# Start-up schedule of a fused attention and FFN block: order of the first batch's values, row selection, first-layer matmuls and scale setup on four engines, with temporary PSUM banks

A Trainium2 kernel in raw Bass, reviewed for correctness before it was run.

## The reference

~~~python
import numpy as np
import jax
import jax.numpy as jnp
def _softmax(x, axis=-1):
    return jax.nn.softmax(x, axis=axis)
def _gelu(x):
    return jax.nn.gelu(x, approximate=True)
def _silu(x):
    return jax.nn.silu(x)
def _sigmoid(x):
    return jax.nn.sigmoid(x)
def _layernorm(x, axis=-1, eps=1e-05):
    m = jnp.mean(x, axis=axis, keepdims=True)
    v = jnp.var(x, axis=axis, keepdims=True)
    return (x - m) / jnp.sqrt(v + eps)
def _scatter_add(tgt, idx, src, axis=0):
    return tgt.at[idx].add(src)
def _segment_sum(src, seg, n):
    return jax.ops.segment_sum(src, seg, n)
kernel_name = 'mk_prb_d1_jaxref_r8_e23d6b'
def setup_inputs(seed: int=0):
    np.random.seed(seed)
    _w = jnp.asarray
    def _L0_attn_setup():
        import jax, jax.numpy as jnp
        import numpy as np
        HIDDEN = 128
        HEADS = 16
        HEAD = HIDDEN // HEADS
        def _ternary_weight(key, shape):
            g = jax.random.normal(key, shape, dtype=jnp.float32)
            return jnp.where(jnp.abs(g) < 0.6, 0.0, jnp.sign(g)).astype(jnp.float32)
        def _tlin(x, w, s, b):
            return jnp.einsum('bsh,oh->bso', x, w) * s + b
        key = jax.random.key(seed)
        ks = jax.random.split(key, 10)
        x = jax.random.normal(ks[0], (2, 256, HIDDEN), dtype=jnp.float32)
        d = {'x': x}
        names = ['q', 'k', 'v', 'o']
        for i, n in enumerate(names):
            d[f'w_{n}'] = _ternary_weight(ks[1 + i], (HIDDEN, HIDDEN))
            d[f's_{n}'] = jnp.float32(0.02)
            d[f'b_{n}'] = jax.random.normal(ks[5 + i], (HIDDEN,), dtype=jnp.float32) * 0.02
        return d
    _L0_attn_in = _L0_attn_setup()
    def _L0_ffn_setup():
        import jax, jax.numpy as jnp
        import numpy as np
        import math
        D_IN = 128
        FEATURES = (512, 512, 128)
        BATCH, SEQ = (8, 256)
        def _conn_dense(kernel_bool, x):
            w = jnp.where(kernel_bool, jnp.float32(1.0), jnp.float32(-1.0))
            return x @ w
        key = jax.random.key(seed)
        kx, kk0, kk1, kk2 = jax.random.split(key, 4)
        x = jax.random.normal(kx, (BATCH, SEQ, D_IN), dtype=jnp.float32)
        k0 = jax.random.randint(kk0, (2 * D_IN, FEATURES[0]), 0, 2).astype(jnp.bool_)
        k1 = jax.random.randint(kk1, (FEATURES[0], FEATURES[1]), 0, 2).astype(jnp.bool_)
        k2 = jax.random.randint(kk2, (FEATURES[1], FEATURES[2]), 0, 2).astype(jnp.bool_)
        s0 = jnp.asarray(1.0 / math.sqrt(2 * D_IN), dtype=jnp.float32)
        s1 = jnp.asarray(1.0 / math.sqrt(FEATURES[0]), dtype=jnp.float32)
        s2 = jnp.asarray(1.0 / math.sqrt(FEATURES[1]), dtype=jnp.float32)
        return {'x': x, 'k0': k0, 'k1': k1, 'k2': k2, 's0': s0, 's1': s1, 's2': s2}
    _L0_ffn_in = _L0_ffn_setup()
    _d = {'L0_attn_x': _L0_attn_in['x'], 'L0_attn_w_q': _L0_attn_in['w_q'], 'L0_attn_s_q': _L0_attn_in['s_q'], 'L0_attn_b_q': _L0_attn_in['b_q'], 'L0_attn_w_k': _L0_attn_in['w_k'], 'L0_attn_s_k': _L0_attn_in['s_k'], 'L0_attn_b_k': _L0_attn_in['b_k'], 'L0_attn_w_v': _L0_attn_in['w_v'], 'L0_attn_s_v': _L0_attn_in['s_v'], 'L0_attn_b_v': _L0_attn_in['b_v'], 'L0_attn_w_o': _L0_attn_in['w_o'], 'L0_attn_s_o': _L0_attn_in['s_o'], 'L0_attn_b_o': _L0_attn_in['b_o'], 'L0_ffn_k0': _L0_ffn_in['k0'], 'L0_ffn_k1': _L0_ffn_in['k1'], 'L0_ffn_k2': _L0_ffn_in['k2'], 'L0_ffn_s0': _L0_ffn_in['s0'], 'L0_ffn_s1': _L0_ffn_in['s1'], 'L0_ffn_s2': _L0_ffn_in['s2']}
    _x0 = _d['L0_attn_x']
    _d['L0_attn_x'] = jax.random.normal(jax.random.fold_in(jax.random.key(seed), 1), (16, 256, 128), dtype=_x0.dtype)
    del _x0
    return _d
def reference(L0_attn_x, L0_attn_w_q, L0_attn_s_q, L0_attn_b_q, L0_attn_w_k, L0_attn_s_k, L0_attn_b_k, L0_attn_w_v, L0_attn_s_v, L0_attn_b_v, L0_attn_w_o, L0_attn_s_o, L0_attn_b_o, L0_ffn_k0, L0_ffn_k1, L0_ffn_k2, L0_ffn_s0, L0_ffn_s1, L0_ffn_s2):
    def _L0_attn_ref(x, w_q, s_q, b_q, w_k, s_k, b_k, w_v, s_v, b_v, w_o, s_o, b_o):
        import jax, jax.numpy as jnp
        import numpy as np
        HIDDEN = 128
        HEADS = 16
        HEAD = HIDDEN // HEADS
        def _ternary_weight(key, shape):
            g = jax.random.normal(key, shape, dtype=jnp.float32)
            return jnp.where(jnp.abs(g) < 0.6, 0.0, jnp.sign(g)).astype(jnp.float32)
        def _tlin(x, w, s, b):
            return jnp.einsum('bsh,oh->bso', x, w) * s + b
        B, S, H = x.shape
        def split_heads(t):
            return t.reshape(B, S, HEADS, HEAD).transpose(0, 2, 1, 3)
        q = split_heads(_tlin(x, w_q, s_q, b_q))
        k = split_heads(_tlin(x, w_k, s_k, b_k))
        v = split_heads(_tlin(x, w_v, s_v, b_v))
        scores = jnp.einsum('bhqd,bhkd->bhqk', q, k) / jnp.sqrt(jnp.float32(HEAD))
        attn = jax.nn.softmax(scores, axis=-1)
        ctx = jnp.einsum('bhqk,bhkd->bhqd', attn, v)
        ctx = ctx.transpose(0, 2, 1, 3).reshape(B, S, H)
        return _tlin(ctx, w_o, s_o, b_o)
    def _L0_ffn_ref(x, k0, k1, k2, s0, s1, s2):
        import jax, jax.numpy as jnp
        import numpy as np
        import math
        D_IN = 128
        FEATURES = (512, 512, 128)
        BATCH, SEQ = (8, 256)
        def _conn_dense(kernel_bool, x):
            w = jnp.where(kernel_bool, jnp.float32(1.0), jnp.float32(-1.0))
            return x @ w
        h = jnp.concatenate([x, -x], axis=-1)
        h = s0 * _conn_dense(k0, h)
        h = jax.nn.relu(h) * 2
        h = s1 * _conn_dense(k1, h)
        h = jax.nn.relu(h) * 2
        h = s2 * _conn_dense(k2, h)
        return h
    x = L0_attn_x
    xn = _layernorm(x, axis=-1)
    x = x + _L0_attn_ref(xn, L0_attn_w_q, L0_attn_s_q, L0_attn_b_q, L0_attn_w_k, L0_attn_s_k, L0_attn_b_k, L0_attn_w_v, L0_attn_s_v, L0_attn_b_v, L0_attn_w_o, L0_attn_s_o, L0_attn_b_o) + _L0_ffn_ref(xn, L0_ffn_k0, L0_ffn_k1, L0_ffn_k2, L0_ffn_s0, L0_ffn_s1, L0_ffn_s2)
    return x
_drawn_inputs = setup_inputs
def setup_inputs(seed=0):
    import zlib
    import numpy as np
    out = dict(_drawn_inputs(seed))
    spreads = {}
    factors = {'L0_attn_w_q': 8.0,
     'L0_attn_b_q': 8.0,
     'L0_attn_w_k': 8.0,
     'L0_attn_b_k': 8.0,
     'L0_attn_w_v': 8.0,
     'L0_attn_b_v': 8.0,
     'L0_attn_w_o': 8.0,
     'L0_attn_b_o': 5.915}
    for name, (base, spread) in spreads.items():
        noise = np.random.default_rng([zlib.crc32(name.encode()), seed]).standard_normal(out[name].shape)
        drawn = base * np.exp(spread * noise) if base else spread * noise
        out[name] = jnp.asarray(drawn.astype(out[name].dtype))
    for name, factor in factors.items():
        out[name] = (out[name] * factor).astype(out[name].dtype)
    return out
~~~

## The kernel before

This version passed the check below.

Parts that the change does not touch are left out, as marked.

~~~python
import itertools
from contextlib import ExitStack
import concourse.bass as bass
from concourse import mybir
BATCH, SEQ, HID = 16, 256, 128
HEADS, DH = 16, 8
HALF = HEADS // 2
FEAT = 512
P = 128
TT = SEQ // P
FB = FEAT // P
PARTS = 2
ROWS = DH * PARTS * PARTS
MROWS = ROWS + PARTS
TILE = P // 2
COLS = HALF * SEQ
QUARTER = HALF // 2
HROWS = PARTS * QUARTER * TT
GROUP = 4
GROUPS = HEADS // GROUP
VC = 32
EPS = 1e-5
EXP_SCALE = float(DH) ** -0.5
X_UP = 2.0 ** 12
W0_DOWN = 2.0 ** -4
W1_DOWN = 2.0 ** -9
XN_MOST = 11.32
LEAST = 1e-15
K_UP = 2.0 ** 14
SCORE_UP = 2.0 ** 28
MAX_UP = 2.0 ** 14
FFN_SCALE = 2.0 * 2.0 * 2.0 / (X_UP * W0_DOWN * W1_DOWN)
FIRST_STEP, LAST_STEP = -2, BATCH + 3
LAST_STEADY = BATCH - 1
LAST_SCORES = [("e", 0), ("m", 0), ("m", 1), ("m", 2), ("e", 1), ("m", 3), ("e", 2), ("m", 4), ("m", 5), ("e", 3),
               ("m", 6), ("e", 4), ("m", 7)] + [("e", n) for n in range(5, 2 * HALF)]
LAST_PAIRS = [0, 1, 0, 1, 2, 0, 2, 1, 0, 2, 1, 2, 0] + [(2, 1, 0)[n % 3] for n in range(2 * HALF)]
WARM_START, WARM_XN, WARM_BOUND, WARM_LN, WARM_QK = 16, 2, 3, 8, 3
TURN = 32
WORK = {"l0a": 0, "max0": 0, "o": 0,
# ... lines 41 to 64 left out
def build(nc, x, w4, bqkv, bo, sc7, k0, k1, k2, out):
    f32, bf16, f16, u8 = mybir.dt.float32, mybir.dt.bfloat16, mybir.dt.float16, mybir.dt.uint8
    ALU, ACT, AX = mybir.AluOpType, mybir.ActivationFunctionType, mybir.AxisListType
    q_scratch = nc.dram_tensor("q_scratch", (2 * DH, PARTS, HALF, SEQ), f16, kind="Internal").ap()
    k_scratch = nc.dram_tensor("k_scratch", (2 * DH, PARTS, HALF, SEQ), f16, kind="Internal").ap()
    with ExitStack() as ctx:
        def sb(name, shape, dt):
            return ctx.enter_context(nc.sbuf_tensor(name, shape, dt))
        def sem(name):
            return ctx.enter_context(nc.semaphore(name))
# ... lines 75 to 140 left out
        def bank(name, count=1):
            return ctx.enter_context(nc.psum_tensor(name, [P, count * 2 * SEQ], f32))
# ... lines 143 to 149 left out
        def last_pair(kind, n):
            at = LAST_SCORES.index((kind, n))
            return [st_pair, s_pair, work_pair][LAST_PAIRS[at]]
        def before_in_pair(kind, n):
            at = LAST_SCORES.index((kind, n))
            return next(LAST_SCORES[i] for i in range(at - 1, -1, -1) if LAST_PAIRS[i] == LAST_PAIRS[at])
        def last_group(lag, g):
            dst = last_pair("e", 2 * HALF - 3) if lag == 1 and g == GROUPS - 1 else ctx_bank
            return dst[:, g % 2 * SEQ:(g % 2 + 1) * SEQ]
        def l2_bank(s):
            return work[0] if s.first == 1 else psum("l2")
        def qk_bank(s):
            return ctx_bank if s.first == 1 else psum("qk")
        def select_bank(n, of):
            if n == 0:
                return s_pair[:, of * 2 * SEQ:(of + 1) * 2 * SEQ]
            return work[0] if of else ctx_bank
        def psum(name):
            return work[WORK[name]]
# ... lines 169 to 251 left out
        N_ATTN_DMAS = 3
        N_FFN_DMAS = 3
        LOADS = 16 * 8
        MAX_LOADS = 16 * 2
        block = ctx.enter_context(nc.Block())
        def wait_group(s, eng, lag, g):
            eng.wait_ge(last_ctx_psum, (3 - lag) * GROUPS + g - 1)
        def split_xT(s, engine, eng, lag):
            s.wait(eng, xT_copied, 2, lag, 2)
            s.wait(eng, l0_psum, 2, lag + 2, 2)
            engine.tensor_tensor(xT_lo[s.par(lag)][:, :], xT[s.par(lag)][:, :], xT_hi[s.par(lag)][:, :],
                                 ALU.subtract).then_inc(xT_split, 1)
        def split_qk(s, engine, eng, lag):
            s.wait(eng, hi_ready, 1, lag, 1)
# ... lines 266 to 357 left out
        def _(pool):
# ... lines 359 to 412 left out
            def split_max(s, lag, half):
# ... lines 414 to 417 left out
                nc.gpsimd.tensor_scalar(max_down[:, :, :], full.rearrange("p x h t -> p x (h t)"), 1.0 / MAX_UP, None,
                                        ALU.mult).then_inc(max_hi_ready, 1)
                nc.gpsimd.tensor_scalar(part[:, :, 0].rearrange("p x h t -> p x (h t)"),
                                        full.rearrange("p x h t -> p x (h t)"), 1.0 / MAX_UP, None, ALU.mult
# ... lines 422 to 480 left out
            for m in (ident, ident16):
                nc.gpsimd.affine_select(out=m[:, :], in_=m[:, :], compare_op=ALU.not_equal, fill=1.0, base=0,
                                        pattern=[[-1, P]], channel_multiplier=1).then_inc(ident_ready, 1)
            nc.gpsimd.memset(ones[:, :], MAX_UP).then_inc(ones_ready, 1)
            nc.gpsimd.memset(zeros[:, :], 0.0).then_inc(ones_ready, 1)
            nc.gpsimd.memset(ones_f32[:, :], 1.0).then_inc(ones_ready, 1)
            run_steps(step, LAST_STEADY)
            drain(Step(BATCH))
        @block.scalar
        def _(act):
            def relu_hi(k, b, dst, ready):
                nc.scalar.activation(dst[:, 2 * k:2 * k + 2, :].rearrange("p m t -> p (m t)"), b[:, :],
                                     ACT.Relu).then_inc(ready, 1)
            def copy_k(n):
# ... lines 495 to 497 left out
                nc.scalar.activation(k_rows[0][:, 2 * n * SEQ:2 * (n + 1) * SEQ], select_bank(n, 1)[:, :], ACT.Identity,
                                     bias=ones_bias[:, :]).then_inc(selected_copied, 1)
            def copy_q(n):
                act.wait_ge(select_psum, 2 * n + 1)
                nc.scalar.activation(q_rows[0][:, 2 * n * SEQ:2 * (n + 1) * SEQ], select_bank(n, 0)[:, :], ACT.Copy
                                     ).then_inc(selected_copied, 1)
            def last_layer_weights():
                act.wait_ge(ffn_weights_loaded, 16 * N_FFN_DMAS)
                nc.scalar.activation(w2[:, :, :].rearrange("p a f -> p (a f)"),
                                     k2_sb[:, :, :].rearrange("p a f -> p (a f)"), ACT.Copy, scale=2.0, bias=-1.0
                                     ).then_inc(w2_ready, 1)
            def first_batch(s):
                last_layer_weights()
                s.wait(act, l0_psum, 2, 0, 1)
                relu_hi(0, psum("l0a"), r0_hi, r0_hi_ready)
                s.wait(act, l0_psum, 2, 0, 2)
                relu_hi(1, psum("l0b"), r0_hi, r0_hi_ready)
                copy_xT(s)
                copy_k(0)
                copy_q(1)
                copy_k(1)
                act.wait_ge(v_ones_ready, 2)
                values(Step(1))
                scale_qk(s)
                copy_q(2)
                copy_k(2)
                copy_q(3)
                copy_k(3)
                s.wait(act, l1_psum, 2, 0, 1)
                relu_hi(0, psum("l1a"), r1_hi, r1_hi_ready)
            def second_batch(s):
                s.wait(act, l1_psum, 2, 1, 2)
                relu_hi(1, psum("l1b"), r1_hi, r1_hi_ready)
                s.wait(act, l0_psum, 2, 0, 1)
                relu_hi(0, psum("l0a"), r0_hi, r0_hi_ready)
                copy_max(s, 1, 0, ctx_bank)
                copy_xT(s)
                s.wait(act, l0_psum, 2, 0, 2)
                relu_hi(1, psum("l0b"), r0_hi, r0_hi_ready)
                scale_qk(s)
                act.wait_ge(w2_ready, 2)
                ffn_out(s)
                s.wait(act, l1_psum, 2, 0, 1)
                s.wait(act, l2_psum, 1, 1, 1)
                relu_hi(0, psum("l1a"), r1_hi, r1_hi_ready)
            def copy_xT(s):
                s.wait(act, xT_psum, 1, -1, 1)
                s.wait(act, v_psum, 1, 1, 1)
                s.wait(act, l0_psum, 2, 1, 2)
                for dst in (xT, xT_hi):
                    nc.scalar.activation(dst[s.par(-1)][:, :], psum("xT")[:, TT * HID:], ACT.Copy, scale=X_UP
                                         ).then_inc(xT_copied, 1)
            def scale_qk(s):
                s.wait(act, qk_psum, 1, -1, 1)
                s.wait(act, lo_ready, 1, 0, 1)
                for n in range(2):
                    nc.scalar.activation(qk[:, n, :], qk_bank(s)[:, n * SEQ:(n + 1) * SEQ], ACT.Identity,
                                         scale=rows_scale[:, n:n + 1], bias=rows_bias[:, n:n + 1]
                                         ).then_inc(qk_scaled, 1)
            def step(s):
                if s.first == 0:
# ... lines 559 to 563 left out
                for j in range(HALF):
# ... lines 565 to 569 left out
                    if j == 0 and s.has(1):
                        s.wait(act, l1_psum, 2, 1, 2)
                        s.wait(act, l2_psum, 1, 2, 1)
                        relu_hi(1, psum("l1b"), r1_hi, r1_hi_ready)
                    if j == 0 and s.has(2):
                        copy_max(s, 2, 1, psum("max1"))
                    if j == 2 and s.has(0):
                        s.wait(act, l1_psum, 2, 1, 2)
                        s.wait(act, l0_psum, 2, 0, 1)
                        relu_hi(0, psum("l0a"), r0_hi, r0_hi_ready)
                    if j == 2 and s.has(1):
                        ffn_out(s)
                    if j == 3 and s.has(0):
                        s.wait(act, l0_psum, 2, 0, 2)
                        relu_hi(1, psum("l0b"), r0_hi, r0_hi_ready)
                    if j == 4 and s.has(-1):
                        copy_xT(s)
                    if j == 4 and s.first == -1:
                        second_layer_weights(0)
                        second_layer_weights(1)
                    if j == 4 and s.has(1):
                        s.wait(act, ctx_psum, 2, 3, 2)
                        values(s)
                    if j == 5 and s.has(1):
                        copy_max(s, 1, 0, psum("max0"))
                    if j == 6 and s.has(-1):
                        if s.first == -1:
                            act.wait_ge(rows_scale_ready, 3)
                        scale_qk(s)
                    if j == 7 and s.has(0):
                        s.wait(act, l1_psum, 2, 0, 1)
                        s.wait(act, l2_psum, 1, 1, 1)
                        relu_hi(0, psum("l1a"), r1_hi, r1_hi_ready)
            def second_layer_weights(half):
                act.wait_ge(signs_ready, 1)
                act.wait_ge(ffn_weights_loaded, 16 * N_FFN_DMAS)
                blocks = slice(half * FB // 2, (half + 1) * FB // 2)
                nc.scalar.activation(w1[:, blocks, :].rearrange("p a f -> p (a f)"),
# ... lines 608 to 613 left out
            def ffn_out(s):
                s.wait(act, l2_psum, 1, 1, 1)
                s.wait(act, y_ready, 1, 3, 1)
                nc.scalar.activation(ffn[s.par(1)][:, :, :].rearrange("p t c -> p (t c)"),
                                     l2_bank(s)[:, 0:TT * HID], ACT.Copy, scale=ffn_scale[:, :]
                                     ).then_inc(ffn_ready, 1)
            def values(s):
                s.wait(act, v_psum, 1, 1, 1)
                nc.scalar.activation(
                    v_ext[s.par(1)][:, :, :, 0:DH],
                    psum("v")[:, 0:TT * HID].rearrange("p (t h d) -> p t h d", t=TT, d=DH), ACT.Copy,
                            scale=sc_down[:, 2:3]
                ).then_inc(v_ready, 1)
            def drain(s):
                def last_exps(lag, j):
# ... lines 629 to 635 left out
                last_exps(2, 0)
                s.wait(act, l1_psum, 2, 1, 2)
                s.wait(act, l2_psum, 1, 2, 1)
                relu_hi(1, psum("l1b"), r1_hi, r1_hi_ready)
# ... lines 640 to 666 left out
            nc.scalar.activation(table_load[:, :], eps[:, :], ACT.Exp)
            act.wait_ge(attn_weights_loaded, 16 * N_ATTN_DMAS)
            nc.scalar.activation(w_abs[:, :, :], w_sb[:, 0:2, :], ACT.Abs).then_inc(w_abs_ready, 1)
            run_steps(step, LAST_STEADY)
            drain(Step(BATCH))
        @block.vector
        def _(dve):
# ... lines 674 to 677 left out
            def select_zeros():
# ... lines 679 to 682 left out
                for par in range(2):
                    nc.vector.memset(ones_bias[par * TILE + ROWS:par * TILE + MROWS, :], MAX_UP
                                     ).then_inc(ones_bias_ready, 1)
            def relu_lo(k, b, hi, lo, ready):
                nc.vector.scalar_tensor_tensor(
                    out=lo[:, 2 * k:2 * k + 2, :].rearrange("p m t -> p (m t)"), in0=b[:, :], scalar=0.0,
                    in1=hi[:, 2 * k:2 * k + 2, :].rearrange("p m t -> p (m t)"),
                    op0=ALU.max, op1=ALU.subtract).then_inc(ready, 1)
            def first_maxima(j):
                dve.wait_ge(s_psum, j + 1)
                pairs = max_pairs(0)
                maxima(j, pairs[j % len(pairs)])
            def cast(s):
                s.wait(dve, qk_scaled, 2, -1, 2)
                s.wait(dve, hi_stored, 32, 0, 0)
                s.wait(dve, lo_ready, 1, 0, 1)
                dst = first_part if s.first == -1 else qk_part
                nc.vector.tensor_copy(dst[:, 0, :, :], qk[:, :, :]).then_inc(hi_ready, 1)
            def first_batch(s):
                output_bias()
                third_layer_weights()
                s.wait(dve, l1_psum, 2, 1, 2)
                s.wait(dve, r0_hi_ready, 2, 0, 1)
                relu_lo(0, psum("l0a"), r0_hi, r0_lo, r0_ready)
                dve.wait_ge(select_psum, 1)
                nc.vector.tensor_copy(q_rows[0][:, 0:2 * SEQ], select_bank(0, 0)[:, :]).then_inc(first_q_copied, 1)
                s.wait(dve, r0_hi_ready, 2, 0, 2)
                relu_lo(1, psum("l0b"), r0_hi, r0_lo, r0_ready)
                first_maxima(0)
                first_maxima(1)
                first_maxima(2)
                cast(s)
                first_maxima(3)
                token_stats(Step(1))
                moments(Step(1))
                first_maxima(4)
                s.wait(dve, r1_hi_ready, 2, 0, 1)
                relu_lo(0, psum("l1a"), r1_hi, r1_lo, r1_ready)
            def second_batch(s):
                first_maxima(5)
                s.wait(dve, r1_hi_ready, 2, 1, 2)
                relu_lo(1, psum("l1b"), r1_hi, r1_lo, r1_ready)
                s.wait(dve, r0_hi_ready, 2, 0, 1)
                s.wait(dve, l1_psum, 2, 1, 2)
                relu_lo(0, psum("l0a"), r0_hi, r0_lo, r0_ready)
                first_maxima(6)
                s.wait(dve, r0_hi_ready, 2, 0, 2)
                relu_lo(1, psum("l0b"), r0_hi, r0_lo, r0_ready)
                cast(s)
                first_maxima(7)
                s.wait(dve, r1_hi_ready, 2, 0, 1)
                s.wait(dve, l2_psum, 1, 1, 1)
                relu_lo(0, psum("l1a"), r1_hi, r1_lo, r1_ready)
            def step(s):
# ... lines 737 to 742 left out
                if s.first == -1:
                    select_zeros()
                    token_stats(s)
                    moments(s)
                    s.wait(dve, meanvar_ready, TT, -1, TT)
                    token_stats(Step(0))
                    s.wait(dve, ln_pool_step, 2, -1, 2)
                    s.wait(dve, meanvar_ready, TT, -1, TT)
                    for tt in range(TT):
                        last = nc.vector.tensor_scalar(xn[:, tt, :], xin[0][:, tt, :], meanvar[:, tt, 0:1],
                                                       rstd[:, tt:tt + 1], ALU.subtract, ALU.mult)
                    last.then_inc(xn_ready, 1)
                    moments(Step(0))
                    scale_signs()
                    row_scales()
                    split_xT(s, nc.vector, dve, -1)
                    first_layer_weights()
                for j in range(HALF):
                    if s.has(1):
                        s.wait(dve, s_psum, HALF, 1, j + 1)
                        s.wait(dve, max_parts_ready, 2, 2, j // QUARTER + 1)
                        pairs = max_pairs(s.batch(1))
                        maxima(j, pairs[j % len(pairs)])
                    if j == 0 and s.has(-1) and s.first > 0:
                        token_stats(s)
                    if j == 1 and s.has(1):
                        s.wait(dve, r1_hi_ready, 2, 1, 2)
                        s.wait(dve, l2_psum, 1, 2, 1)
                        relu_lo(1, psum("l1b"), r1_hi, r1_lo, r1_ready)
# ... lines 772 to 777 left out
                    if j == 3 and s.has(0):
                        s.wait(dve, l1_psum, 2, 1, 2)
                        s.wait(dve, r0_hi_ready, 2, 0, 1)
                        relu_lo(0, psum("l0a"), r0_hi, r0_lo, r0_ready)
                    if j == 4 and s.has(3):
                        turn_back(s, 3)
                    if j == 4 and s.has(0):
                        s.wait(dve, r0_hi_ready, 2, 0, 2)
                        relu_lo(1, psum("l0b"), r0_hi, r0_lo, r0_ready)
                    if j == 5 and s.has(2):
# ... lines 788 to 794 left out
                    if j == 7 and s.has(0):
                        s.wait(dve, r1_hi_ready, 2, 0, 1)
                        s.wait(dve, l2_psum, 1, 1, 1)
                        relu_lo(0, psum("l1a"), r1_hi, r1_lo, r1_ready)
            def moments(s):
                s.wait(dve, xn_ready, 1, 0, 1)
                s.wait(dve, ln_step, TT, -1, TT)
# ... lines 802 to 826 left out
            def finish(s, lag, b):
# ... lines 828 to 830 left out
                nc.vector.scalar_tensor_tensor(
                    out=outs[s.par(lag)][:, :, :].rearrange("p t c -> p (t c)"), in0=b[:, 0:TT * HID],
                    scalar=sc_sb[:, 3:4], in1=y[s.par(lag)][:, :, :].rearrange("p t c -> p (t c)"),
                    op0=ALU.mult, op1=ALU.add).then_inc(out_ready, 1)
            def drain(s):
                for j in range(HALF):
# ... lines 837 to 839 left out
                    if j == 0:
                        s.wait(dve, r1_hi_ready, 2, 1, 2)
                        s.wait(dve, l2_psum, 1, 2, 1)
                        relu_lo(1, psum("l1b"), r1_hi, r1_lo, r1_ready)
# ... lines 844 to 866 left out
                nc.vector.tensor_tensor(ctxn[:, :, GROUPS - 1, :], turned[:, GROUPS - 1, :, 0:DH],
                                        rden[:, GROUPS - 1, :].unsqueeze(2).to_broadcast([P, SEQ // TURN, DH]),
                                        ALU.mult).then_inc(last_ctxn_ready, 1)
                dve.wait_ge(last_ctxn_ready, 1)
                turn_back(s, 1)
                finish(s, 1, st_pair)
            def output_bias():
                dve.wait_ge(bo_loaded, 16)
                dve.wait_ge(bias_psum, 1)
                nc.vector.scalar_tensor_tensor(out=bo_sb[:, 0, :], in0=st_pair[:, 2 * SEQ:2 * SEQ + HID], scalar=sc_sb[:, 3:4],
                                               in1=bo_sb[:, 0, :], op0=ALU.mult, op1=ALU.add
                                               ).then_inc(bias_ready, 1)
            def scale_signs():
                s01 = sc_sb[:, 4:6]
                dve.wait_ge(attn_weights_loaded, 16 * N_ATTN_DMAS)
                nc.vector.tensor_scalar(sc_down[:, :], sc_sb[:, 0:3], 1.0 / X_UP, None, ALU.mult
                                        ).then_inc(sc_down_ready, 1)
                nc.vector.tensor_scalar(sgn[:, 0:2], s01, 0.0, None, ALU.is_gt)
                nc.vector.tensor_scalar(sgn[:, 2:4], s01, 0.0, None, ALU.is_lt).then_inc(setup_step, 1)
                dve.wait_ge(setup_step, 1)
                nc.vector.tensor_tensor(sgn[:, 0:2], sgn[:, 0:2], sgn[:, 2:4], ALU.subtract).then_inc(setup_step, 1)
                dve.wait_ge(setup_step, 2)
                nc.vector.tensor_scalar(sgn[:, 4:5], sgn[:, 0:1], W0_DOWN, None, ALU.mult)
                nc.vector.tensor_scalar(sgn[:, 5:6], sgn[:, 1:2], 2.0 * W1_DOWN, None, ALU.mult)
                nc.vector.tensor_scalar(sgn[:, 6:7], sgn[:, 1:2], -W1_DOWN, None, ALU.mult).then_inc(signs_ready, 1)
                nc.vector.tensor_tensor(sgn[:, 2:4], sgn[:, 0:2], s01, ALU.mult).then_inc(setup_step, 1)
                dve.wait_ge(ones_ready, 3)
                nc.vector.tensor_scalar(bv_wide[:, :], ones_f32[:, :], bqkv_sb[:, 2:3], None, ALU.mult
                                        ).then_inc(bv_wide_ready, 1)
            def first_layer_weights():
                dve.wait_ge(setup_step, 4)
                nc.vector.tensor_scalar(w0[:, :], w0d[:, :], sgn[:, 4:5], None, ALU.mult).then_inc(w0_ready, 1)
            def row_scales():
                u32 = mybir.dt.uint32
                dve.wait_ge(w_sum_psum, 1)
                nc.vector.tensor_tensor(most[:, :], work[0][:, 0:2], sc_sb[:, 0:2], ALU.mult
                                        ).then_inc(bound_step, 1)
                nc.vector.scalar_tensor_tensor(out=b_abs[:, :], in0=bqkv_sb[:, 0:2], scalar=-1.0,
                                               in1=bqkv_sb[:, 0:2], op0=ALU.mult, op1=ALU.max
                                               ).then_inc(bound_step, 1)
                dve.wait_ge(bound_step, 2)
                nc.vector.scalar_tensor_tensor(out=most[:, :], in0=most[:, :], scalar=-1.0, in1=most[:, :],
                                               op0=ALU.mult, op1=ALU.max).then_inc(bound_step, 1)
                nc.vector.tensor_scalar(b_abs[:, :], b_abs[:, :], LEAST, None, ALU.max).then_inc(bound_step, 1)
                dve.wait_ge(bound_step, 4)
                nc.vector.scalar_tensor_tensor(out=most[:, :], in0=most[:, :], scalar=XN_MOST, in1=b_abs[:, :],
                                               op0=ALU.mult, op1=ALU.add).then_inc(bound_step, 1)
                dve.wait_ge(bound_step, 5)
                nc.vector.tensor_tensor(most_qk[:, :], most[:, 0:1], most[:, 1:2], ALU.mult).then_inc(most_ready, 1)
                dve.wait_ge(most_ready, 1)
                nc.vector.tensor_scalar(most[:, :].bitcast(u32), most[:, :].bitcast(u32), 0x7F800000, None,
                                        ALU.bitwise_and).then_inc(bound_step, 1)
                dve.wait_ge(ffn_weights_loaded, 16 * N_FFN_DMAS)
                nc.vector.tensor_tensor(w0d[:, :], k0_sb[:, 0, :], k0_sb[:, 1, :], ALU.subtract
                                        ).then_inc(setup_step, 1)
                dve.wait_ge(most_psum, 1)
                nc.vector.tensor_copy(most_qk[:, :], work[0][:, 2:3]).then_inc(most_read, 1)
                dve.wait_ge(bound_step, 6)
                dve.wait_ge(most_read, 1)
                nc.vector.tensor_scalar(most_qk[:, :].bitcast(u32), most_qk[:, :].bitcast(u32), 0x7F800000, None,
                                        ALU.bitwise_and).then_inc(bound_step, 1)
                nc.vector.tensor_scalar(up[:, 0:1], most[:, 1:2], 1.0 / K_UP, None, ALU.mult).then_inc(bound_step, 1)
                dve.wait_ge(bound_step, 8)
                nc.vector.reciprocal(up[:, 1:2], up[:, 0:1]).then_inc(bound_step, 1)
# ... lines 931 to 936 left out
                dve.wait_ge(bound_step, 11)
                nc.vector.tensor_tensor(up[:, 0:1], up[:, 0:1], most_qk[:, :], ALU.mult).then_inc(bound_step, 1)
                dve.wait_ge(bound_step, 12)
                nc.vector.tensor_tensor(rows_scale[:, :], sc_down[:, 0:2], up[:, :], ALU.mult
                                        ).then_inc(rows_scale_ready, 1)
                nc.vector.tensor_tensor(rows_bias[:, :], bqkv_sb[:, 0:2], up[:, :], ALU.mult
                                        ).then_inc(rows_scale_ready, 1)
            def third_layer_weights():
                nc.vector.scalar_tensor_tensor(out=ffn_scale[:, :], in0=sgn[:, 2:3], scalar=FFN_SCALE,
                                               in1=sgn[:, 3:4], op0=ALU.mult, op1=ALU.mult).then_inc(setup_step, 1)
                dve.wait_ge(setup_step, 5)
                nc.vector.tensor_tensor(ffn_scale[:, :], ffn_scale[:, :], sc_sb[:, 6:7], ALU.mult
                                        ).then_inc(w2_ready, 1)
# ... lines 950 to 952 left out
        def _(pe):
            mm = nc.tensor.matmul
            USERS = [("max1", 2, max_rows_ready, 2, 2), ("l0a", 0, r0_ready, 2, 1), ("l2", 1, ffn_ready, 1, 1),
                     ("l0b", 0, r0_ready, 2, 2), ("v", 1, v_ready, 1, 1), ("xT", -1, xT_copied, 2, 2),
                     ("max0", 1, max_rows_ready, 2, 1), ("qk", -1, qk_scaled, 2, 2), ("o", 3, out_ready, 1, 1),
                     ("l1a", 0, r1_ready, 2, 1), ("l1b", 0, r1_ready, 2, 2)]
            def take_bank(s, name):
                users = [u for u in USERS if WORK[u[0]] == WORK[name]]
                at = [u[0] for u in users].index(name)
# ... lines 962 to 998 left out
            def context(s, lag, half):
                if s.batch(lag) == half == 0:
                    pe.wait_ge(qk_scaled, 6)
                s.wait(pe, probs_ready, HALF, lag, QUARTER * (half + 1))
                s.wait(pe, ctx_turned, 2, lag, half)
                if half == 0:
                    s.wait(pe, v_ready, 1, lag, 1)
                context_group(s, lag, 2 * half)
                context_group(s, lag, 2 * half + 1).then_inc(ctx_psum, 1)
# ... lines 1008 to 1016 left out
            def max_to_rows(s, lag, half, b):
                s.wait(pe, max_parts_ready, 2, lag, half + 1)
                b = b[:, :].bitcast(f16)
                nc.tensor.transpose(b[:, 0:P], max_part[half][:, :], ident16[:, :]).then_inc(maxT_psum, 1)
            def layer0(s, k, b):
                for m in range(2):
                    c = (2 * k + m) * P
                    for n, part in enumerate((xT_hi, xT_lo)):
                        last = mm(b[:, m * SEQ:(m + 1) * SEQ], w0[:, c:c + P], part[s.par(0)][:, :],
                                  start=n == 0, stop=n == 1)
                last.then_inc(l0_psum, 1)
            def layer1_block(b, m):
                for kk in range(FB):
# ... lines 1030 to 1054 left out
            def drain(s):
# ... lines 1056 to 1070 left out
                def exps(lag, j):
                    n = (2 - lag) * HALF + j
                    if n == 1:
                        s.wait(pe, r1_ready, 2, 1, 2)
                        s.wait(pe, out_ready, 1, 4, 1)
                        s.wait(pe, max_rows_ready, 2, 2, 1)
# ... lines 1077 to 1079 left out
                def group(lag, g):
# ... lines 1081 to 1085 left out
                    if lag == 1:
                        s.wait(pe, v_ready, 1, 1, 1)
                    if g % 2 == 0:
                        s.wait(pe, ctx_turned, 2, lag, g // 2)
# ... lines 1090 to 1094 left out
                maxima(0)
                layer1_block(psum("l1b"), 3).then_inc(l1_psum, 1)
                maxima(1)
                maxima(2)
                group(3, 2)
                s.wait(pe, r1_ready, 2, 1, 1)
                max_to_rows(s, 2, 1, b)
                exps(2, 1)
# ... lines 1103 to 1119 left out
                group(2, 0)
                s.wait(pe, v_ready, 1, 1, 1)
                max_to_rows(s, 1, 1, b)
                exps(2, 7)
# ... lines 1124 to 1142 left out
                output(s, 1, st_pair)
            def keep_warm(n, b=st_pair):
                for _ in range(n):
                    nc.tensor.transpose(b[:, 0:P], ident[:, :], ident[:, :])
            def select_rows(n):
                if n == 0:
                    pe.wait_ge(select_ready, 8)
                    pe.wait_ge(hi_ready, 1)
                    pe.wait_ge(lo_ready, 1)
                elif n == 1:
                    pe.wait_ge(r0_ready, 1)
                else:
                    pe.wait_ge(selected_copied, 2 * n - 1)
                for of in range(2):
                    dst = select_bank(n, of)
                    for c in range(2):
                        for part in range(PARTS):
                            last = mm(dst[:, c * SEQ:(c + 1) * SEQ], select[:, of, part, 2 * n + c, :],
                                      first_part[:, part, of, :], start=part == 0, stop=part == 1)
                    last.then_inc(select_psum, 1)
            def first_scores(j):
                if j == 0:
                    pe.wait_ge(bias_ready, 1)
                    pe.wait_ge(first_q_copied, 1)
                pe.wait_ge(selected_copied, j // 2 * 2 + 1)
                pairs = max_pairs(0)
                if j >= len(pairs):
                    pe.wait_ge(max_ready, j + 1 - len(pairs))
                max_scores(Step(1), j, pairs[j % len(pairs)])
            def next_xT(s):
                s.wait(pe, xn_ready, 1, -1, 1)
                for tt in range(TT):
                    c = (TT + tt) * P
                    last = nc.tensor.transpose(psum("xT")[:, c:c + P], xn[:, tt, :], ident[:, :])
                last.then_inc(xT_psum, 1)
            def next_qk(s):
                b = qk_bank(s) if s.first == 1 else take_bank(s, "qk")
                s.wait(pe, xT_copied, 2, -1, 2)
                for n in range(2):
                    last = mm(b[:, n * SEQ:(n + 1) * SEQ], w_sb[:, n, :], xT[s.par(-1)][:, :],
                              start=True, stop=True)
                last.then_inc(qk_psum, 1)
            def first_batch(s):
                pe.wait_ge(bv_wide_ready, 1)
                mm(st_pair[:, 2 * SEQ:2 * SEQ + HID], bv_wide[:, :], w_sb[:, 3, :], start=True, stop=True
                   ).then_inc(bias_psum, 1)
                pe.wait_ge(w0_ready, 1)
                s.wait(pe, xT_split, 1, 0, 1)
                layer0(s, 0, take_bank(s, "l0a"))
                layer0(s, 1, take_bank(s, "l0b"))
                values(Step(1), take_bank(s, "xT"))
                next_xT(s)
                select_rows(0)
                select_rows(1)
                first_scores(0)
                first_scores(1)
                next_qk(s)
                select_rows(2)
                first_scores(2)
                first_scores(3)
                select_rows(3)
                pe.wait_ge(w1_ready, 2)
                s.wait(pe, r0_ready, 2, 0, 2)
                pe.wait_ge(v_ready, 1)
                layer1_block(take_bank(s, "l1a"), 0)
                first_scores(4)
                layer1_block(psum("l1a"), 1).then_inc(l1_psum, 1)
                layer1_block(take_bank(s, "l1b"), 2)
            def second_batch(s):
                first_scores(5)
                layer1_block(psum("l1b"), 3).then_inc(l1_psum, 1)
                pe.wait_ge(selected_copied, 7)
                max_to_rows(s, 1, 0, ctx_bank)
                s.wait(pe, xT_split, 1, 0, 1)
                layer0(s, 0, psum("l0a"))
                s.wait(pe, r1_ready, 2, 1, 1)
                next_xT(s)
                first_scores(6)
                layer0(s, 1, take_bank(s, "l0b"))
                s.wait(pe, max_rows_ready, 2, 1, 1)
                next_qk(s)
                pe.wait_ge(w2_ready, 2)
                s.wait(pe, r0_ready, 2, 0, 1)
                layer2(s, l2_bank(s))
                first_scores(7)
                s.wait(pe, r0_ready, 2, 0, 2)
                layer1_block(take_bank(s, "l1a"), 0)
                layer1_block(psum("l1a"), 1).then_inc(l1_psum, 1)
                layer1_block(take_bank(s, "l1b"), 2)
                scores_for_exp(s, 1, 0)
            def step(s):
# ... lines 1234 to 1239 left out
                for j in range(HALF):
# ... lines 1241 to 1244 left out
                    if j == 0 and s.has(1):
                        layer1_block(psum("l1b"), 3).then_inc(l1_psum, 1)
                    if j == 0 and s.has(2):
                        max_to_rows(s, 2, 1, take_bank(s, "max1"))
                    if j == 1 and s.has(3):
                        context(s, 3, 1)
                    if j == 2 and s.has(0):
                        s.wait(pe, xT_split, 1, 0, 1)
                        if s.first == 2:
                            pe.wait_ge(ffn_ready, 1)
# ... lines 1255 to 1278 left out
                    if j == 6 and s.has(0):
                        s.wait(pe, r0_ready, 2, 0, 2)
                        if s.has(1):
                            s.wait(pe, v_ready, 1, 1, 1)
                        layer1_block(take_bank(s, "l1a"), 0)
                    if j == 7 and s.has(0):
                        layer1_block(psum("l1a"), 1).then_inc(l1_psum, 1)
                        layer1_block(take_bank(s, "l1b"), 2)
                    if j == HALF - 1 and s.has(1):
# ... lines 1288 to 1291 left out
            keep_warm(WARM_START)
            pe.wait_ge(attn_weights_loaded, 16 * N_ATTN_DMAS)
            pe.wait_ge(w_abs_ready, 1)
            pe.wait_ge(ones_ready, 3)
            for n in range(2):
                last = mm(work[0][:, n:n + 1], w_abs[:, n, :], ones_f32[:, 0:1], start=True, stop=True)
# ... lines 1298 to 1301 left out
def kernel(L0_attn_x, L0_attn_w_q, L0_attn_s_q, L0_attn_b_q, L0_attn_w_k, L0_attn_s_k, L0_attn_b_k,
# ... lines 1303 to 1329 left out
    args = [nc.dram_tensor(n, a.shape, mybir.dt.from_np(a.dtype), kind="ExternalInput").ap()
            for n, a in arrays.items()]
    out = nc.dram_tensor("out", (BATCH, SEQ, HID), mybir.dt.float32, kind="ExternalOutput").ap()
# ... lines 1333 to 1336 left out
~~~

## The change

The change shortens the path from the first layer norm to the first attention scores. The values of batch 0, the transposes of batch 1, the row selection and the first scores now go ahead of the FFN's first layer on the tensor engine. The FFN weight preparation and the low half of xT move off the critical setup into the first batch's step. During that step `first_bank` gives the FFN layers temporary PSUM banks, with explicit waits on whoever used each bank before.

~~~diff
--- before.py
+++ after.py
@@ -155,8 +155,10 @@
             return next(LAST_SCORES[i] for i in range(at - 1, -1, -1) if LAST_PAIRS[i] == LAST_PAIRS[at])
         def last_group(lag, g):
             dst = last_pair("e", 2 * HALF - 3) if lag == 1 and g == GROUPS - 1 else ctx_bank
             return dst[:, g % 2 * SEQ:(g % 2 + 1) * SEQ]
+        def first_bank(name):
+            return {"l0a": work[2], "l0b": work[1], "l1a": work[0]}[name]
         def l2_bank(s):
             return work[0] if s.first == 1 else psum("l2")
         def qk_bank(s):
             return ctx_bank if s.first == 1 else psum("qk")
@@ -506,26 +508,27 @@
                 nc.scalar.activation(w2[:, :, :].rearrange("p a f -> p (a f)"),
                                      k2_sb[:, :, :].rearrange("p a f -> p (a f)"), ACT.Copy, scale=2.0, bias=-1.0
                                      ).then_inc(w2_ready, 1)
             def first_batch(s):
+                copy_xT(s)
+                second_layer_weights(1)
                 last_layer_weights()
-                s.wait(act, l0_psum, 2, 0, 1)
-                relu_hi(0, psum("l0a"), r0_hi, r0_hi_ready)
-                s.wait(act, l0_psum, 2, 0, 2)
-                relu_hi(1, psum("l0b"), r0_hi, r0_hi_ready)
-                copy_xT(s)
                 copy_k(0)
                 copy_q(1)
                 copy_k(1)
                 act.wait_ge(v_ones_ready, 2)
                 values(Step(1))
                 scale_qk(s)
+                s.wait(act, l0_psum, 2, 0, 1)
+                relu_hi(0, first_bank("l0a"), r0_hi, r0_hi_ready)
                 copy_q(2)
                 copy_k(2)
+                s.wait(act, l0_psum, 2, 0, 2)
+                relu_hi(1, first_bank("l0b"), r0_hi, r0_hi_ready)
                 copy_q(3)
                 copy_k(3)
                 s.wait(act, l1_psum, 2, 0, 1)
-                relu_hi(0, psum("l1a"), r1_hi, r1_hi_ready)
+                relu_hi(0, first_bank("l1a"), r1_hi, r1_hi_ready)
             def second_batch(s):
                 s.wait(act, l1_psum, 2, 1, 2)
                 relu_hi(1, psum("l1b"), r1_hi, r1_hi_ready)
                 s.wait(act, l0_psum, 2, 0, 1)
@@ -585,9 +588,8 @@
                     if j == 4 and s.has(-1):
                         copy_xT(s)
                     if j == 4 and s.first == -1:
                         second_layer_weights(0)
-                        second_layer_weights(1)
                     if j == 4 and s.has(1):
                         s.wait(act, ctx_psum, 2, 3, 2)
                         values(s)
                     if j == 5 and s.has(1):
@@ -698,27 +700,29 @@
                 s.wait(dve, lo_ready, 1, 0, 1)
                 dst = first_part if s.first == -1 else qk_part
                 nc.vector.tensor_copy(dst[:, 0, :, :], qk[:, :, :]).then_inc(hi_ready, 1)
             def first_batch(s):
+                weights_difference()
+                third_layer_weights()
                 output_bias()
-                third_layer_weights()
-                s.wait(dve, l1_psum, 2, 1, 2)
-                s.wait(dve, r0_hi_ready, 2, 0, 1)
-                relu_lo(0, psum("l0a"), r0_hi, r0_lo, r0_ready)
                 dve.wait_ge(select_psum, 1)
                 nc.vector.tensor_copy(q_rows[0][:, 0:2 * SEQ], select_bank(0, 0)[:, :]).then_inc(first_q_copied, 1)
-                s.wait(dve, r0_hi_ready, 2, 0, 2)
-                relu_lo(1, psum("l0b"), r0_hi, r0_lo, r0_ready)
+                split_xT(Step(-1), nc.vector, dve, -1)
+                first_layer_weights()
                 first_maxima(0)
                 first_maxima(1)
+                cast(s)
+                s.wait(dve, r0_hi_ready, 2, 0, 1)
+                relu_lo(0, first_bank("l0a"), r0_hi, r0_lo, r0_ready)
                 first_maxima(2)
-                cast(s)
                 first_maxima(3)
+                s.wait(dve, r0_hi_ready, 2, 0, 2)
+                relu_lo(1, first_bank("l0b"), r0_hi, r0_lo, r0_ready)
                 token_stats(Step(1))
+                first_maxima(4)
                 moments(Step(1))
-                first_maxima(4)
                 s.wait(dve, r1_hi_ready, 2, 0, 1)
-                relu_lo(0, psum("l1a"), r1_hi, r1_lo, r1_ready)
+                relu_lo(0, first_bank("l1a"), r1_hi, r1_lo, r1_ready)
             def second_batch(s):
                 first_maxima(5)
                 s.wait(dve, r1_hi_ready, 2, 1, 2)
                 relu_lo(1, psum("l1b"), r1_hi, r1_lo, r1_ready)
@@ -751,13 +755,13 @@
                     for tt in range(TT):
                         last = nc.vector.tensor_scalar(xn[:, tt, :], xin[0][:, tt, :], meanvar[:, tt, 0:1],
                                                        rstd[:, tt:tt + 1], ALU.subtract, ALU.mult)
                     last.then_inc(xn_ready, 1)
-                    moments(Step(0))
+                    bounds()
                     scale_signs()
                     row_scales()
-                    split_xT(s, nc.vector, dve, -1)
-                    first_layer_weights()
+                    moments(Step(0))
+                    values_bias()
                 for j in range(HALF):
                     if s.has(1):
                         s.wait(dve, s_psum, HALF, 1, j + 1)
                         s.wait(dve, max_parts_ready, 2, 2, j // QUARTER + 1)
@@ -875,8 +879,12 @@
                 dve.wait_ge(bias_psum, 1)
                 nc.vector.scalar_tensor_tensor(out=bo_sb[:, 0, :], in0=st_pair[:, 2 * SEQ:2 * SEQ + HID], scalar=sc_sb[:, 3:4],
                                                in1=bo_sb[:, 0, :], op0=ALU.mult, op1=ALU.add
                                                ).then_inc(bias_ready, 1)
+            def values_bias():
+                dve.wait_ge(ones_ready, 3)
+                nc.vector.tensor_scalar(bv_wide[:, :], ones_f32[:, :], bqkv_sb[:, 2:3], None, ALU.mult
+                                        ).then_inc(bv_wide_ready, 1)
             def scale_signs():
                 s01 = sc_sb[:, 4:6]
                 dve.wait_ge(attn_weights_loaded, 16 * N_ATTN_DMAS)
                 nc.vector.tensor_scalar(sc_down[:, :], sc_sb[:, 0:3], 1.0 / X_UP, None, ALU.mult
@@ -889,16 +897,18 @@
                 nc.vector.tensor_scalar(sgn[:, 4:5], sgn[:, 0:1], W0_DOWN, None, ALU.mult)
                 nc.vector.tensor_scalar(sgn[:, 5:6], sgn[:, 1:2], 2.0 * W1_DOWN, None, ALU.mult)
                 nc.vector.tensor_scalar(sgn[:, 6:7], sgn[:, 1:2], -W1_DOWN, None, ALU.mult).then_inc(signs_ready, 1)
                 nc.vector.tensor_tensor(sgn[:, 2:4], sgn[:, 0:2], s01, ALU.mult).then_inc(setup_step, 1)
-                dve.wait_ge(ones_ready, 3)
-                nc.vector.tensor_scalar(bv_wide[:, :], ones_f32[:, :], bqkv_sb[:, 2:3], None, ALU.mult
-                                        ).then_inc(bv_wide_ready, 1)
+            def weights_difference():
+                dve.wait_ge(ffn_weights_loaded, 16 * N_FFN_DMAS)
+                nc.vector.tensor_tensor(w0d[:, :], k0_sb[:, 0, :], k0_sb[:, 1, :], ALU.subtract
+                                        ).then_inc(setup_step, 1)
             def first_layer_weights():
                 dve.wait_ge(setup_step, 4)
                 nc.vector.tensor_scalar(w0[:, :], w0d[:, :], sgn[:, 4:5], None, ALU.mult).then_inc(w0_ready, 1)
-            def row_scales():
+            def bounds():
                 u32 = mybir.dt.uint32
+                dve.wait_ge(attn_weights_loaded, 16 * N_ATTN_DMAS)
                 dve.wait_ge(w_sum_psum, 1)
                 nc.vector.tensor_tensor(most[:, :], work[0][:, 0:2], sc_sb[:, 0:2], ALU.mult
                                         ).then_inc(bound_step, 1)
                 nc.vector.scalar_tensor_tensor(out=b_abs[:, :], in0=bqkv_sb[:, 0:2], scalar=-1.0,
@@ -915,11 +925,10 @@
                 nc.vector.tensor_tensor(most_qk[:, :], most[:, 0:1], most[:, 1:2], ALU.mult).then_inc(most_ready, 1)
                 dve.wait_ge(most_ready, 1)
                 nc.vector.tensor_scalar(most[:, :].bitcast(u32), most[:, :].bitcast(u32), 0x7F800000, None,
                                         ALU.bitwise_and).then_inc(bound_step, 1)
-                dve.wait_ge(ffn_weights_loaded, 16 * N_FFN_DMAS)
-                nc.vector.tensor_tensor(w0d[:, :], k0_sb[:, 0, :], k0_sb[:, 1, :], ALU.subtract
-                                        ).then_inc(setup_step, 1)
+            def row_scales():
+                u32 = mybir.dt.uint32
                 dve.wait_ge(most_psum, 1)
                 nc.vector.tensor_copy(most_qk[:, :], work[0][:, 2:3]).then_inc(most_read, 1)
                 dve.wait_ge(bound_step, 6)
                 dve.wait_ge(most_read, 1)
@@ -1148,11 +1157,9 @@
                 if n == 0:
                     pe.wait_ge(select_ready, 8)
                     pe.wait_ge(hi_ready, 1)
                     pe.wait_ge(lo_ready, 1)
-                elif n == 1:
-                    pe.wait_ge(r0_ready, 1)
-                else:
+                elif n > 1:
                     pe.wait_ge(selected_copied, 2 * n - 1)
                 for of in range(2):
                     dst = select_bank(n, of)
                     for c in range(2):
@@ -1182,42 +1189,45 @@
                     last = mm(b[:, n * SEQ:(n + 1) * SEQ], w_sb[:, n, :], xT[s.par(-1)][:, :],
                               start=True, stop=True)
                 last.then_inc(qk_psum, 1)
             def first_batch(s):
+                values(Step(1), take_bank(s, "xT"))
+                next_xT(s)
                 pe.wait_ge(bv_wide_ready, 1)
                 mm(st_pair[:, 2 * SEQ:2 * SEQ + HID], bv_wide[:, :], w_sb[:, 3, :], start=True, stop=True
                    ).then_inc(bias_psum, 1)
-                pe.wait_ge(w0_ready, 1)
-                s.wait(pe, xT_split, 1, 0, 1)
-                layer0(s, 0, take_bank(s, "l0a"))
-                layer0(s, 1, take_bank(s, "l0b"))
-                values(Step(1), take_bank(s, "xT"))
-                next_xT(s)
                 select_rows(0)
                 select_rows(1)
                 first_scores(0)
                 first_scores(1)
                 next_qk(s)
+                pe.wait_ge(w0_ready, 1)
+                s.wait(pe, xT_split, 1, 0, 1)
+                pe.wait_ge(v_ready, 1)
+                s.wait(pe, xT_copied, 2, -1, 2)
+                layer0(s, 0, first_bank("l0a"))
                 select_rows(2)
                 first_scores(2)
                 first_scores(3)
+                s.wait(pe, qk_scaled, 2, -1, 2)
+                layer0(s, 1, first_bank("l0b"))
                 select_rows(3)
+                first_scores(4)
                 pe.wait_ge(w1_ready, 2)
                 s.wait(pe, r0_ready, 2, 0, 2)
-                pe.wait_ge(v_ready, 1)
-                layer1_block(take_bank(s, "l1a"), 0)
-                first_scores(4)
-                layer1_block(psum("l1a"), 1).then_inc(l1_psum, 1)
-                layer1_block(take_bank(s, "l1b"), 2)
+                pe.wait_ge(selected_copied, 7)
+                layer1_block(first_bank("l1a"), 0)
+                layer1_block(first_bank("l1a"), 1).then_inc(l1_psum, 1)
+                layer1_block(psum("l1b"), 2)
             def second_batch(s):
                 first_scores(5)
                 layer1_block(psum("l1b"), 3).then_inc(l1_psum, 1)
-                pe.wait_ge(selected_copied, 7)
                 max_to_rows(s, 1, 0, ctx_bank)
+                s.wait(pe, r0_ready, 2, 1, 1)
+                next_xT(s)
                 s.wait(pe, xT_split, 1, 0, 1)
+                s.wait(pe, r1_ready, 2, 1, 1)
                 layer0(s, 0, psum("l0a"))
-                s.wait(pe, r1_ready, 2, 1, 1)
-                next_xT(s)
                 first_scores(6)
                 layer0(s, 1, take_bank(s, "l0b"))
                 s.wait(pe, max_rows_ready, 2, 1, 1)
                 next_qk(s)
~~~

## The check

The check is the build for the chip, then a run in the instruction-level simulator with its race detector on. The run must end, and the outputs must be finite and agree with the reference within bounds. The ways it can end:

A. it passes
B. a data race: two accesses to the same memory (SBUF, PSUM or DRAM) that nothing orders, a PSUM bank conflict among them
C. a semaphore race: a wait that different increments can meet, or an increment or clear that is not ordered with a wait and can change what the wait sees
D. deadlock or hang: instructions wait on each other for ever, whether the build finds the cycle, the simulator stops, or the run times out
E. NaN or inf turns up in an output or on the way
F. wrong values: finite, but they differ from the reference by more than the check allows
G. a read of memory that was never written or still holds another tile's data, or an access out of bounds
H. the build refuses the kernel: no space, an operand or instruction that the hardware rules do not allow, or a check of the builder such as low-precision accumulation
I. the chip stops the program with an error

## The review, before the run

**Which banks the names mean**

Three work banks remain beside `st_pair`, `s_pair` and `ctx_bank`. The visible part of `WORK` puts l0a, max0 and o in bank 0. The rest follows from the old version, which passed.

- `v` and `xT` share a bank, at columns 0:256 and 256:512.
- `l0b` is not in bank 0. The old `select_rows(1)` wrote `work[0]` after only `r0_ready >= 1`.
- `l0b` is not in the v/xT bank. The old `values(Step(1), take_bank(s, "xT"))` followed `layer0` and could not wait for `r0_ready` 2, because DVE needed `select_psum` 1 first. Without that wait it would have overwritten l0b.
- `qk` is not in bank 0, because `select_rows(2)` would overwrite it.
- `qk` is not in the v/xT bank, because the old `next_qk` ran with no wait on `v_ready`.

So `qk` and `l0b` share a bank. The new `s.wait(pe, qk_scaled, 2, -1, 2)` before `layer0(s, 1, first_bank("l0b"))` agrees.

**Least trusted place: `next_qk(s)` in PE's `first_batch`**

For `s.first == 0` it still executes `take_bank(s, "qk")`. In `USERS`, the entry before qk in that bank is `("l0b", 0, r0_ready, 2, 2)`, which at step 0 means `r0_ready >= 2`. The body of `take_bank` is hidden. However, the old version had no other wait protecting DVE's `relu_lo(1, psum("l0b"), ...)` from this matmul, so the wait must be there.

In the old order both `layer0` calls preceded `next_qk`. Now both follow it, and the chain closes:

- PE at `next_qk` needs `r0_ready` 2.
- DVE raises `r0_ready` in `relu_lo`, after `r0_hi_ready`. It is already stopped earlier, in `cast(s)`, which needs `qk_scaled` 4.
- ACT raises `r0_hi_ready` after `l0_psum`. It is already stopped earlier, in `scale_qk(s)`, which needs `qk_psum` 2.
- PE raises `qk_psum` at the end of `next_qk` and `l0_psum` in `layer0`. Both lie behind the blocked wait.

At step -1 the same call is harmless, since l0b belongs to batch -1. Step 1 uses `ctx_bank`. Only step 0 is caught.

**Second suspicion: `xT_split`**

DVE's split for batch 0 moved behind `select_psum` 1, while `copy_xT` for batch 1 now comes first on ACT. If Pool splits batch 1, its increment could arrive first and satisfy PE's `xT_split >= 1`. The Pool code is hidden. PE does not reach that wait before the cycle above.

**Checked and safe**

- `setup_step`: `scale_signs` gives 1 to 3, `weights_difference` 4, `third_layer_weights` 5. The waits for 4 and 5 match this order, all on DVE.
- `sgn[:, 2:4]` is read in `third_layer_weights` without its own wait. DVE's later wait on `most_read` covers it, since `row_scales` follows `scale_signs`.
- `bounds` now waits for `attn_weights_loaded` before reading `sc_sb` and `bqkv_sb`. `bound_step` still counts 6 before `row_scales`.
- `select_rows(1)` without `r0_ready`: `work[0]` last held the bound sums. DVE read them before the cast that raises `hi_ready`, and `select_rows(0)` waits for that.
- `selected_copied` still runs k0, q1, k1, q2, k2, q3, k3. The waits of `2 * n - 1` and 7 fit.
- `values` as PE's first write to the xT bank: step -1's `next_qk` already waited for both copies of batch 0's xT.
- `w1_ready` still reaches 2, with half 1 moved to ACT's `first_batch`. `w2_ready` still reaches 2.
- `first_bank("l1a")` is `work[0]`, guarded by `selected_copied` 7. `psum("l1b")` is guarded by `r0_ready` 2.
- Shapes, dtypes and numerics are unchanged.

**Chances:** A 6%, B 4%, C 6%, D 80%, E 1%, F 1%, G 1%, H 1%, I 0%.

Forecast: D

## The result

The version deadlocked.

~~~text
DeadlockException: Deadlock detected!
simulate(): machine quiescent with 12 timeline(s) still parked — deadlock:
  core 0 I-1226: parked on SemWait { wait: SyncWait { sync_type: semaphore, id: 148, ant_name: Some("qk_psum"), wait_mode: sem_ge_imm, wait_value: Some(2), wait_reg: None }, receive_overhead_ns: 4 }
  core 0 I-2101: parked on SemWait { wait: SyncWait { sync_type: semaphore, id: 149, ant_name: Some("qk_scaled"), wait_mode: sem_ge_imm, wait_value: Some(4), wait_reg: None }, receive_overhead_ns: 11 }
  core 0 I-3137: parked on SemWait { wait: SyncWait { sync_type: semaphore, id: 163, ant_name: Some("r0_ready"), wait_mode: sem_ge_imm, wait_value: Some(2), wait_reg: None }, receive_overhead_ns: 12 }
  core 0 I-622: parked on SemWait { wait: SyncWait { sync_type: semaphore, id: 150, ant_name: Some("hi_ready"), wait_mode: sem_ge_imm, wait_value: Some(2), wait_reg: None }, receive_overhead_ns: 35 }
  core 0 I-624: parked on DeviceAcquire { device: Engine { engine: Pool, component: WAIT_STAGE }, role: OTHER, parts: DeviceParts { mask: 65535, mode: 0 } }
  core 0 I-625: parked on DeviceAcquire { device: Engine { engine: Pool, component: WAIT_STAGE }, role: OTHER, parts: DeviceParts { mask: 65535, mode: 0 } }
  core 0 I-627: parked on DeviceAcquire { device: Engine { engine: Pool, component: WAIT_STAGE }, role: OTHER, parts: DeviceParts { mask: 65535, mode: 0 } }
  core 0 I-629: parked on DeviceAcquire { device: Engine { engine: Pool, component: WAIT_STAGE }, role: OTHER, parts: DeviceParts { mask: 65535, mode: 0 } }
  core 0 I-631: parked on DeviceAcquire { device: Engine { engine: Pool, component: WAIT_STAGE }, role: OTHER, parts: DeviceParts { mask: 65535, mode: 0 } }
  core 0 I-633: parked on DeviceAcquire { device: Engine { engine: Pool, component: WAIT_STAGE }, role: OTHER, parts: DeviceParts { mask: 65535, mode: 0 } }
  core 0 I-635: parked on DeviceAcquire { device: Engine { engine: Pool, component: WAIT_STAGE }, role: OTHER, parts: DeviceParts { mask: 65535, mode: 0 } }
  core 0 I-70: parked on SemWait { wait: SyncWait { sync_type: semaphore, id: 150, ant_name: Some("hi_ready"), wait_mode: sem_ge_imm, wait_value: Some(2), wait_reg: None }, receive_overhead_ns: 0 }
  Core 0: DVE waits for ACT, ACT waits for PE, PE waits for DVE.
  Core 0: DVE is stuck at I-2101 (EventSemaphore, just before kernel.py:702): qk_scaled (Sem149) is 2 and must be >= 4. ACT I-1227 (Activation, kernel.py:557) would add 1, but comes 1 instruction after I-1226, where ACT is stuck; 29 more instructions would add to it.
[cut]
~~~

## The repair

A later version passed the same check. Against the failing version:

~~~diff
--- before.py
+++ after.py
@@ -1177,19 +1177,21 @@
                     pe.wait_ge(max_ready, j + 1 - len(pairs))
                 max_scores(Step(1), j, pairs[j % len(pairs)])
             def next_xT(s):
                 s.wait(pe, xn_ready, 1, -1, 1)
                 for tt in range(TT):
                     c = (TT + tt) * P
                     last = nc.tensor.transpose(psum("xT")[:, c:c + P], xn[:, tt, :], ident[:, :])
                 last.then_inc(xT_psum, 1)
             def next_qk(s):
-                b = qk_bank(s) if s.first == 1 else take_bank(s, "qk")
+                b = qk_bank(s) if s.first in (0, 1) else take_bank(s, "qk")
+                if s.first == 0:
+                    s.wait(pe, qk_scaled, 2, 0, 2)
                 s.wait(pe, xT_copied, 2, -1, 2)
                 for n in range(2):
                     last = mm(b[:, n * SEQ:(n + 1) * SEQ], w_sb[:, n, :], xT[s.par(-1)][:, :],
                               start=True, stop=True)
                 last.then_inc(qk_psum, 1)
             def first_batch(s):
                 values(Step(1), take_bank(s, "xT"))
                 next_xT(s)
                 pe.wait_ge(bv_wide_ready, 1)
~~~

## Why

**The fault.** In `next_qk(s)` the failing version still runs `b = qk_bank(s) if s.first == 1 else take_bank(s, "qk")` at step 0. The change moved both `layer0` calls behind `next_qk(s)` in PE's `first_batch`. The wait inside `take_bank` still belongs to the old order.

**Code order at step 0:**

- PE: `select_rows(1)`, `first_scores(0)`, `first_scores(1)`, `next_qk(s)`, then `layer0(s, 0, first_bank("l0a"))`, and later `layer0(s, 1, first_bank("l0b"))`.
- ACT: `copy_k(1)`, `values(Step(1))`, `scale_qk(s)`, then `relu_hi(0, first_bank("l0a"), ...)`, and later `relu_hi(1, first_bank("l0b"), ...)`.
- DVE: `first_maxima(0)`, `first_maxima(1)`, `cast(s)`, then the two `relu_lo` calls that raise `r0_ready`.

**The counts.** A wait with per-batch count c, lag l and part k at step 0 asks for c·(−l) + k.

- In `cast`, `s.wait(dve, qk_scaled, 2, -1, 2)` asks for 4. DVE is parked on exactly that, just before kernel.py:702, with the value at 2.
- In `scale_qk`, `s.wait(act, qk_psum, 1, -1, 1)` asks for 2. ACT is parked there at I-1226.
- The entry `("l0b", 0, r0_ready, 2, 2)` asks for `r0_ready` 2. That is the wait of I-3137.

**Where PE stands.** I-3137 is printed without its engine or line. DVE has passed `first_maxima(1)`, so PE has issued `first_scores(1)`. ACT still lacks `qk_psum` 2, so PE has not finished `next_qk`. The explicit `s.wait(pe, r0_ready, 2, 0, 2)` of `first_batch` comes later. The only place left is `take_bank(s, "qk")`. The value 2 also shows that the earlier user is l0b, since l0a of batch 0 would ask for 1.

**The cycle.** PE holds back `qk_psum` and waits for DVE's `r0_ready`. DVE holds that back and waits in `cast` for ACT's `qk_scaled`. ACT holds that back and waits for PE's `qk_psum`. The tool prints the same ring: "DVE waits for ACT, ACT waits for PE, PE waits for DVE."

Moving `cast` alone would not open it. `r0_ready` 2 needs `r0_hi_ready`, which needs `l0_psum` from `layer0`, and both `layer0` calls lie behind `next_qk` in PE's own order.

The waits on `hi_ready` 2 (I-622, I-70) need the increment of the blocked `cast`. The Pool instructions parked on WAIT_STAGE are queued in the same stall.

**The repair.** `s.first in (0, 1)` sends step 0 to `qk_bank(s)`, which returns `psum("qk")`. The wait on l0b is gone. This is a cure. In the new order the last user of that bank before `next_qk` is batch 0's own qk, and l0b comes afterwards.

The added `s.wait(pe, qk_scaled, 2, 0, 2)` asks for 2, that is, for ACT to have read batch 0's qk. In the shown code this already follows from `pe.wait_ge(hi_ready, 1)` in `select_rows(0)`, because step -1's `cast` waited for the same count. The line states the true dependency directly.

The opposite direction was already in the failing version: `s.wait(pe, qk_scaled, 2, -1, 2)` before `layer0(s, 1, first_bank("l0b"))`.

The repair touches nothing else. The moved weight preparation, `bounds`, `values_bias`, the new ACT order and the dropped `r0_ready` wait in `select_rows(1)` all stand in the version that passed.

**Not settled.** The body of `take_bank` is not shown, and the tool text is cut. Whether the version passes with the new `qk_scaled` line removed is not shown.

## On a chip

The fault would hang a chip as well: each engine would stop at a semaphore wait whose increment lies behind another stopped engine, and the execute would run into its timeout. This rests on the code's order and on the Trainium skill, "Debugging Trainium Hangs", which names unsatisfiable semaphore waits as a cause of kernel hangs; no chip run is shown.

## The review in hindsight

The review was right, in letter and in mechanism. The deciding step was to ask what `take_bank(s, "qk")` waits for at step 0 although its body was hidden.

It first placed `qk` and `l0b` in one bank by ruling out the other two. It then argued that the old version, which passed, "had no other wait protecting DVE's `relu_lo(1, psum("l0b"), ...)` from this matmul, so the wait must be there". The printed `r0_ready` wait of 2 confirms both steps. The review also gave the other two waits of the cycle with their values, `qk_scaled` 4 and `qk_psum` 2.

Its second suspicion, that another batch's increment could satisfy `xT_split` early, is not borne out. The repair leaves those lines alone, and the later version passed the same check with the race detector on.

## What to carry to other kernels

When work is moved across a helper that waits for the previous user of a shared bank, work out again who that user is at the new place. A fixed table of users describes one order, and in a special start-up step the listed predecessor may now run later on the same engine. Move the guard with the order: wait for every use of the bank that may still be open there (here `layer0` into `first_bank("l0a")` waits for both `v_ready` and `xT_copied`), and give the displaced user a wait of its own. For each moved wait, check that every increment it needs can be reached without passing the waiter itself.
